# A change to a kernel

A Trainium2 kernel in raw Bass. Each change is traced through the code before it is run; then its result is given, and at the end why.

## The inputs

The reference program's inputs, by name, type and shape:

~~~text
x: float32 [16, 112, 256]
ctx_1024: float32 [16, 375, 256]
mask_Bx1xSxS2_ff1: float32 [16, 1, 112, 375]
g_xattn: float32 [2]
g_ffn: float32 [2]
L0_xattn_Wq: float32 [256, 1024]
L0_xattn_Wk: float32 [256, 1024]
L0_xattn_Wv: float32 [256, 1024]
L0_xattn_Wo: float32 [1024, 256]
L0_xattn_bo: float32 [256]
L0_ffn_w_gate: float32 [768, 256]
L0_ffn_w_up: float32 [768, 256]
L0_ffn_w_down: float32 [256, 768]
L1_xattn_wq_w: float32 [256, 256]
L1_xattn_wq_b: float32 [256]
L1_xattn_wk_w: float32 [256, 256]
L1_xattn_wk_b: float32 [256]
L1_xattn_wv_w: float32 [256, 256]
L1_xattn_wv_b: float32 [256]
L1_xattn_wo_w: float32 [256, 256]
L1_xattn_wo_b: float32 [256]
L1_ffn_norm_weight: float32 [256]
L1_ffn_router_w: float32 [8, 256]
L1_ffn_sw1: float32 [256, 1024]
L1_ffn_sb1: float32 [1024]
L1_ffn_sw2: float32 [1024, 256]
L1_ffn_sb2: float32 [256]
L1_ffn_ew1: float32 [8, 256, 1024]
L1_ffn_eb1: float32 [8, 1024]
L1_ffn_ew2: float32 [8, 1024, 256]
L1_ffn_eb2: float32 [8, 256]
~~~

## The kernel

This version passes the check below. Parts that the changes do not touch are left out, as marked.

~~~python
import concourse.bass as bass
from concourse import mybir
from contextlib import ExitStack
F32 = mybir.dt.float32
F16 = mybir.dt.float16
U32 = mybir.dt.uint32
I32 = mybir.dt.int32
ALU = mybir.AluOpType
ACT = mybir.ActivationFunctionType
AX = mybir.AxisListType
B, S, D, NC = 16, 112, 256, 375
T = B * S
KD = D // 128
NKV, KV = 3, 125
H = 16
DH0, DH1 = 64, 16
# ... lines 17 to 30 left out
NP = H // 2
# ... lines 32 to 35 left out
def wait(eng, sem, n):
    if not (isinstance(n, int) and n <= 0):
        eng.wait_ge(sem, n)
class Chain:
    def __init__(self, eng, sem):
        self.eng, self.sem, self.n = eng, sem, 0
# ... lines 42 to 45 left out
def make_allocators(nc, ctx):
    def sb(name, shape, dt=F32):
        return ctx.enter_context(nc.sbuf_tensor(name, shape, dt))
    def ps(name, shape, dt=F32):
        return ctx.enter_context(nc.psum_tensor(name, shape, dt))
    def sem(name):
        return ctx.enter_context(nc.semaphore(name))
# ... lines 53 to 61 left out
        sb, ps, sem = make_allocators(nc, ctx)
# ... lines 63 to 83 left out
def norm_phase(nc, tag, x_res, ident32, xh, xl, n_out=None, rms_w=None, quant=None):
    with ExitStack() as ctx:
        sb, ps, sem = make_allocators(nc, ctx)
# ... lines 87 to 96 left out
        chain, var_ready, std_ready = sem(f"{tag}_chain"), sem(f"{tag}_var_ready"), sem(f"{tag}_std_ready")
# ... lines 98 to 182 left out
        sb, ps, sem = make_allocators(nc, ctx)
# ... lines 184 to 207 left out
def products(nc, out, pairs):
    n = len(pairs)
    for i, (wh, wl, mh, ml) in enumerate(pairs):
        nc.tensor.matmul(out, wh, mh, start=(i == 0), stop=False)
        nc.tensor.matmul(out, wh, ml, start=False, stop=False)
        last = nc.tensor.matmul(out, wl, mh, start=False, stop=(i == n - 1))
    return last
def attention0_phase(nc, A, x_res, xh, xl, ident32, ident16, tanh_g):
    SC = float(DH0) ** -0.5 / (WS * WS)
    with ExitStack() as ctx:
        sb, ps, sem = make_allocators(nc, ctx)
        wq, wk, wv = (sb(f"a0_{n}", [128, 2, KD, IN0], F16) for n in ("wq", "wk", "wv"))
# ... lines 220 to 227 left out
        bo = sb("a0_bo", [S, D])
        bo_g = sb("a0_bo_g", [S, D])
        gate = sb("a0_gate", [S, 1])
        ctx32 = sb("a0_ctx32", [128, KD, NC])
        ch, cl = sb("a0_ch", [128, KD, NC], F16), sb("a0_cl", [128, KD, NC], F16)
        ks = sb("a0_ks", [128, H, NC], F16)
        qs = sb("a0_qs", [128, H, 2, S], F16)
        vh, vl = sb("a0_vh", [KV, NKV, IN0], F16), sb("a0_vl", [KV, NKV, IN0], F16)
# ... lines 236 to 239 left out
        rsum, rinv = sb("a0_rsum", [S, H]), sb("a0_rinv", [S, H])
        on = sb("a0_on", [S, IN0])
# ... lines 242 to 244 left out
        ps_o = ps("a0_ps_o", [128, 2, 512])
        ps_j = ps("a0_ps_j", [128, 2, 512])
# ... lines 247 to 253 left out
        FIRST = ["K0", "Q0", "K1", "K2", "K3", "K4", "K5"]
        JOBS = [["K6", "V00"], ["K7", "V01"], ["V02", "Q1"], ["V10", "V11", "OT0"], ["V12", "OT1"], ["K0", "Q0"],
                ["K1", "K2"], ["K3", "K4", "K5"]]
        BODY = [n for js in JOBS for n in js]
# ... lines 258 to 303 left out
        def number(b, name):
            if isinstance(b, int) and b < 1:
                if name in NEXTS:
                    return (FIRST.index(name) if b < 0 else
                            len(FIRST) - len(LASTS) + BODY.index(name))
                return len(FIRST) + [n for n in BODY if n not in LASTS].index(name)
            if isinstance(b, int) and b == B:
                return B * len(BODY) + (len(FIRST) - len(LASTS) - (len(BODY) - NEXT)) + LASTS.index(name)
            return b * len(BODY) + (len(FIRST) - len(LASTS) + BODY.index(name))
        def bank_of(b, name):
            if isinstance(b, int):
                return number(b, name) % 2
            return (len(FIRST) - len(LASTS) + BODY.index(name)) % 2
# ... lines 317 to 419 left out
            def evacuate(name, bank, number):
                wait(act, job_done, number + 1)
                if name[0] == "V":
                    c, t = int(name[1]), int(name[2])
                    last = nc.scalar.activation(vh[:, t, c * 512:(c + 1) * 512], ps_j[0:KV, bank, :], ACT.Copy)
                elif name[0] == "K":
                    p = int(name[1])
                    for i in range(2):
                        r = slice(64 * i, 64 * i + 64)
                        last = nc.scalar.activation(ks[r, 2 * p + i, :], ps_j[r, bank, 0:NC], ACT.Copy)
                elif name[0] == "Q":
                    p = int(name[1])
                    for i in range(2):
                        r = slice(64 * i, 64 * i + 64)
                        last = nc.scalar.activation(
                            qs[r, 8 * p + i:8 * p + 8:2, 0, :],
                            ps_j[r, bank, 0:4 * S].rearrange("p (h s) -> p h s", h=4), ACT.Copy)
                else:
                    k = 4 * int(name[2])
                    last = nc.scalar.activation(flat(oth[:, k:k + 4, :]), ps_j[:, bank, 0:4 * S], ACT.Copy)
                last.then_inc(job_hi, 1)
# ... lines 441 to 443 left out
            def body(b, steps):
                for what, arg, off in steps:
                    if what == "S":
                        act.wait_ge(max_ready, b * NP + (arg + 1))
                        wait(act, pl_done, b * NP + (arg - 1))
                        for i in range(2):
                            h = 2 * arg + i
                            nc.scalar.activation(p32[:, arg % 2, i, :], ps_s[0:S, i, 0:NC], ACT.Exp,
                                                 bias=nb[:, arg % 2, i:i + 1], scale=SC,
                                                 accum_out=rsum[:, h:h + 1]).then_inc(exp_done, 1)
                    elif what == "H":
                        act.wait_ge(exp_done, b * H + (2 * arg + 2))
                        wait(act, p_transposed, b * H + 2 * (arg - 3))
                        nc.scalar.activation(ph[:, arg % 4, :, :], p32[:, arg % 2, :, :], ACT.Copy
                                             ).then_inc(ph_done, 1)
                    elif what == "C":
                        act.wait_ge(job_done, number(b, "V12") + 1)
                        split_context(b + 1)
                    elif what == "J":
                        evacuate(arg, bank_of(b, arg), number(b, arg))
            batches(act, "act", body)
        @block.gpsimd
        def _(pool):
# ... lines 467 to 472 left out
            with pool.Fori(0, B) as b:
                xb = x_res[:, bass.ds(b, 1), :].rearrange("p a d -> p (a d)")
# ... lines 475 to 479 left out
        def _(dve):
# ... lines 481 to 487 left out
            def evacuate(name, bank, number, dup_wait):
                wait(dve, job_hi, number + 1)
                if name[0] == "V":
                    c, t = int(name[1]), int(name[2])
                    cc = slice(c * 512, (c + 1) * 512)
                    last = nc.vector.tensor_tensor(vl[:, t, cc], ps_j[0:KV, bank, :], vh[:, t, cc], ALU.subtract)
                elif name[0] == "K":
                    p = int(name[1])
                    for i in range(2):
                        r, o = slice(64 * i, 64 * i + 64), slice(64 - 64 * i, 128 - 64 * i)
                        last = nc.vector.tensor_tensor(ks[o, 2 * p + i, :], ps_j[r, bank, 0:NC],
                                                       ks[r, 2 * p + i, :], ALU.subtract)
                elif name[0] == "Q":
                    p = int(name[1])
                    for i in range(2):
                        r = slice(64 * i, 64 * i + 64)
                        hh = slice(8 * p + i, 8 * p + 8, 2)
                        last = nc.vector.tensor_tensor(
# ... lines 506 to 509 left out
                    for i in range(2):
                        r, o = slice(64 * i, 64 * i + 64), slice(64 - 64 * i, 128 - 64 * i)
                        hh = slice(8 * p + i, 8 * p + 8, 2)
                        last = nc.vector.tensor_copy(qs[o, hh, :, :], qs[r, hh, :, :])
                else:
                    k = 4 * int(name[2])
                    last = nc.vector.tensor_tensor(flat(otl[:, k:k + 4, :]), ps_j[:, bank, 0:4 * S],
# ... lines 517 to 523 left out
            n0 = link.n
            def body(b, steps):
                c = 0
                def chained(instruction):
                    nonlocal c
                    c += 1
                    instruction.then_inc(chain, 1)
                    dve.wait_ge(chain, b * (NP + 2) + (n0 + c - (0 if isinstance(b, int) and b == 0 else 1)))
                for what, arg, off in steps:
                    bb = b + off
# ... lines 534 to 552 left out
                    elif what == "O":
                        hh = slice(8 * arg, 8 * arg + 8)
# ... lines 555 to 563 left out
                    elif what == "W":
                        xb = x_res[:, bass.ds(bb, 1), :].rearrange("p a d -> p (a d)")
# ... lines 566 to 569 left out
def feed_forward0_phase(nc, A, x_res, xh, xl, sx, ident32, tanh_g):
    with ExitStack() as ctx:
        sb, ps, sem = make_allocators(nc, ctx)
# ... lines 573 to 588 left out
        NJ = 2 * OC0
# ... lines 590 to 592 left out
        def _(pe):
            def group(g):
                for j in range(NJ):
                    w, o = (wup, wgt)[j // OC0], j % OC0
                    wait(pe, copied, g * NJ + (j - 5))
                    mm = products(nc, pj[:, j % 6, 0:GW], [
# ... lines 599 to 604 left out
            for t in range(B):
# ... lines 606 to 610 left out
                mm = products(nc, po[0:S, t % 2, 0:D], [
# ... lines 612 to 661 left out
        def add_down(dve, g, gate):
            for t in range(g * TG, (g + 1) * TG):
                dve.wait_ge(down_done, t + 1)
                nc.vector.scalar_tensor_tensor(out=x_res[:, t, :], in0=po[0:S, t % 2, 0:D], scalar=gate[:],
                                               in1=x_res[:, t, :], op0=ALU.mult, op1=ALU.add).then_inc(x_done, 1)
        @block.vector
        def _(dve):
# ... lines 669 to 673 left out
            with dve.Fori(0, NG) as g:
                for i, src in enumerate((U, G)):
                    dve.wait_ge(copied, g * NJ + (i + 1) * OC0)
# ... lines 677 to 729 left out
def quantise_weights(nc, A, wup, wgt, wdn, ident32):
    NU, ND = OC0 * D, KD * FF0
    NW = 2 * NU + ND
    with ExitStack() as ctx:
        sb, ps, sem = make_allocators(nc, ctx)
# ... lines 735 to 738 left out
        w_in, chain, ready, transposed, hi_done, lo_done = (sem(f"qw_{n}") for n in (
# ... lines 740 to 757 left out
        def _(dve):
            link = Chain(dve, chain)
            blocks = lambda a: a[:].rearrange("p (n b) -> p n b", b=QBLK)
            spread = lambda a: a[:].unsqueeze(2).to_broadcast([128, NW // QBLK, QBLK])
# ... lines 762 to 764 left out
            link(nc.vector.reciprocal(binv[:], bscale[:]))
# ... lines 766 to 769 left out
            for n, (dst, k, c0, srcs) in enumerate(groups):
                dve.wait_ge(hi_done, n + 1)
                cc = slice(c0, c0 + 128 * len(srcs))
                nc.vector.scalar_tensor_tensor(out=dst[:, 1, k, cc], in0=tp[:, n % 4, 0:128 * len(srcs)], scalar=WS,
                                               in1=dst[:, 0, k, cc], op0=ALU.mult, op1=ALU.subtract
                                               ).then_inc(lo_done, 1)
        @block.tensor
        def _(pe):
            pe.wait_ge(ready, 1)
            for n, (dst, k, c0, srcs) in enumerate(groups):
                if n >= 4:
                    pe.wait_ge(lo_done, n - 3)
                for i, s in enumerate(srcs):
                    mm = nc.tensor.transpose(tp[:, n % 4, i * 128:(i + 1) * 128], q[:, s:s + 128], ident32[:])
                mm.then_inc(transposed, 1)
        @block.scalar
        def _(act):
            for n, (dst, k, c0, srcs) in enumerate(groups):
                act.wait_ge(transposed, n + 1)
                nc.scalar.activation(dst[:, 0, k, c0:c0 + 128 * len(srcs)], tp[:, n % 4, 0:128 * len(srcs)],
                                     ACT.Copy, scale=WS).then_inc(hi_done, 1)
def attention1_phase(nc, A, x_res, xh, xl, ident32, ident16, tanh_g):
# ... lines 792 to 797 stand in the diff
        split_phase(nc, "a1w", [
            (A[f"L1_xattn_{n}_w"].rearrange("(k p) n -> p k n", p=128), flat(w[:, 0]), flat(w[:, 1]))
            for n, w in (("wk", wk), ("wq", wq), ("wv", wv), ("wo", wo))], KD * D)
        maskt = sb("a1_mask", [S, B, NC])
        bias_in = sb("a1_bias_in", [128, 3, KD])
        bias = sb("a1_bias", [128, 3, KD])
        bo, bo_g = sb("a1_bo", [S, D]), sb("a1_bo_g", [S, D])
        gate = sb("a1_gate", [S, 1])
        own = sb("a1_own", [128, HG], F16)
        ctx32 = sb("a1_ctx32", [128, KD, NC])
        ch, cl = sb("a1_ch", [128, KD, NC], F16), sb("a1_cl", [128, KD, NC], F16)
        kh, kl = sb("a1_kh", [128, KD, NC], F16), sb("a1_kl", [128, KD, NC], F16)
        q2 = sb("a1_q2", [128, KD, 2, S], F16)
        qm = sb("a1_qm", [128, H, 2, S], F16)
        vh, vl = sb("a1_vh", [KV, NKV, D], F16), sb("a1_vl", [KV, NKV, D], F16)
# ... lines 813 to 816 left out
        pt = sb("a1_pt", [KV, 4, 2, NKV, 128], F16)
        mx, nb = sb("a1_mx", [S, 2, 2]), sb("a1_nb", [S, 2, 2])
        rsum, rinv = sb("a1_rsum", [S, B * H]), sb("a1_rinv", [S, H])
        on = sb("a1_on", [S, D])
        oth, otl = sb("a1_oth", [128, KD, S], F16), sb("a1_otl", [128, KD, S], F16)
        ps_s = ps("a1_ps_s", [128, 2, 512])
        ps_t = ps("a1_ps_t", [128, 2, 1024], F16)
        ps_o = ps("a1_ps_o", [128, 512])
        ps_w = ps("a1_ps_w", [128, 512])
# ... lines 826 to 886 stand in the diff
        block = ctx.enter_context(nc.Block())
        @block.sync
        def _(sp):
            sp.dma_start(ctx32[:], A["ctxT"][:, :, 0:NC].rearrange("k p n -> p k n")).then_inc(ctx_in, 16)
            sp.dma_start(bias_in[:], A["L1_qkv_bT"]).then_inc(small_in, 16)
            sp.dma_start(bo[:], A["L1_xattn_wo_b"].partition_broadcast(S)).then_inc(small_in, 16)
            sp.dma_start(maskt[:], A["mask"].rearrange("b s n -> s b n")).then_inc(mask_in, 16)
            with sp.Fori(1, B) as b:
                sp.wait_ge(ctx_lo, b)
                sp.dma_start(ctx32[:], A["ctxT"][:, :, bass.ds(b * NC, NC)].rearrange("k p n -> p k n")
                             ).then_inc(ctx_in, 16)
        @block.tensor
        def _(pe):
# ... lines 900 to 908 stand in the diff
                         ch[:, k, :], cl[:, k, :]) for k in range(KD)])
                elif name[0] == "Q":
                    last = products(nc, ps_j[:, bank, 0:S], [
                        (wq[:, 0, k, i * 128:(i + 1) * 128], wq[:, 1, k, i * 128:(i + 1) * 128],
                         xh[:, k, bass.ds(b_next * S, S)], xl[:, k, bass.ds(b_next * S, S)]) for k in range(KD)])
                else:
                    for k in range(KD):
# ... lines 916 to 936 stand in the diff
                            for n, (part, keys) in enumerate(((0, kh), (0, kl), (1, kh))):
# ... lines 938 to 945 stand in the diff
                                for t in range(NKV):
                                    c = (part * NKV + t) * S
                                    mm = nc.tensor.transpose(ps_t[0:KV, i, c:c + S],
# ... lines 949 to 979 stand in the diff
            walk(pe, "pe", body)
        @block.scalar
        def _(act):
            wait(act, small_in, 32)
            nc.scalar.mul(bias[:], bias_in[:], WS).then_inc(bias_ready, 1)
            wait(act, bias_ready, 1)
            def split_context(b):
                wait(act, ctx_in, 16 * b + 16)
                nc.scalar.activation(ch[:], ctx32[:], ACT.Copy).then_inc(ctx_hi, 1)
            def evacuate(name, bank, number, copies=None):
# ... lines 990 to 996 stand in the diff
                elif name[0] == "Q":
                    if copies is not None:
                        wait(act, qm_ready, copies)
                    nc.scalar.activation(q2[:, i, 0, :], ps_j[:, bank, 0:S], ACT.Identity, bias=bias[:, 0, i:i + 1]
                                         ).then_inc(job_hi, 1)
                else:
                    for k in range(KD):
                        last = nc.scalar.activation(oth[:, k, :], ps_j[:, bank, k * S:(k + 1) * S], ACT.Identity,
                                                    bias=bias[:, 2, k:k + 1])
# ... lines 1006 to 1042 stand in the diff
            nc.gpsimd.memset(pt[:], 0.0).then_inc(pt_zeroed, 1)
            nc.gpsimd.memset(own[:], 1.0).then_inc(own_made, 1)
            wait(pool, own_made, 1)
            nc.gpsimd.affine_select(out=own[:], in_=own[:], compare_op=ALU.is_ge, fill=0.0, base=0,
                                    pattern=[[-DH1, HG]], channel_multiplier=1).then_inc(own_made, 1)
            wait(pool, own_made, 2)
            nc.gpsimd.affine_select(out=own[:], in_=own[:], compare_op=ALU.is_ge, fill=0.0, base=DH1 - 1,
                                    pattern=[[DH1, HG]], channel_multiplier=-1).then_inc(own_made, 1)
            wait(pool, own_made, 3)
            def own_rows(g, number):
                wait(pool, job_lo, number + 1)
                nc.gpsimd.tensor_tensor(
# ... lines 1055 to 1080 stand in the diff
                nc.vector.tensor_tensor(cl[:], ctx32[:], ch[:], ALU.subtract).then_inc(ctx_lo, 1)
            def low(out, src, b, hi):
                return nc.vector.scalar_tensor_tensor(out=out, in0=src, scalar=b, in1=hi, op0=ALU.add,
                                                      op1=ALU.subtract)
            def evacuate(name, bank, number):
# ... lines 1086 to 1092 stand in the diff
                    last = low(q2[:, i, 1, :], ps_j[:, bank, 0:S], bias[:, 0, i:i + 1], q2[:, i, 0, :])
                else:
                    for k in range(KD):
                        last = low(otl[:, k, :], ps_j[:, bank, k * S:(k + 1) * S], bias[:, 2, k:k + 1], oth[:, k, :])
# ... lines 1097 to 1141 stand in the diff
                                scalar=-3.0e38, op0=ALU.add, op1=ALU.max, accum_out=mx[:, arg % 2, i:i + 1])
# ... lines 1143 to 1166 stand in the diff
def router_phase(nc, A, xh, xl, own_gate, slot_idx, tile_expert, tile_b1, wT, b2, xg, ident32, tanh_g):
    with ExitStack() as ctx:
        sb, ps, sem = make_allocators(nc, ctx)
        rw = sb("r_w", [128, 2, KD, E], F16)
        split_phase(nc, "rw", [(A["router_wT"], flat(rw[:, 0]), flat(rw[:, 1]))], KD * E)
# ... lines 1172 to 1183 left out
        before = sb("r_before", [S, 128], F16)
        ones = sb("r_ones", [S, 128], F16)
        sums = sb("r_sums", [128, 2, B, E])
        count = sb("r_count", [128, B, E])
# ... lines 1188 to 1198 left out
        names = ("b1_in", "b2_in", "logits", "exp_done", "chain", "consts", "both_ready", "ranked", "wts_ready",
                 "ones_set", "transposed", "wT_hi", "b2_hi", "split_done", "z_set", "cleared")
        (b1_in, b2_in, logits, exp_done, chain, consts, both_ready, ranked, wts_ready, ones_set, transposed,
         wT_hi, b2_hi, split_done, z_set, cleared) = (sem(f"r_{n}") for n in names)
        block = ctx.enter_context(nc.Block())
        @block.sync
        def _(sp):
# ... lines 1206 to 1208 left out
            sp.dma_start(xg.rearrange("(p r) d -> p r d", p=128),
                         zeros[:].unsqueeze(1).to_broadcast([128, MAXT, D])).then_inc(cleared, 16)
# ... lines 1211 to 1226 left out
        def _(pe):
            for t in range(B):
                tt = slice(t * S, (t + 1) * S)
                mm = products(nc, pr[0:S, t * E:(t + 1) * E], [
                    (xh[:, k, tt], xl[:, k, tt], rw[:, 0, k, :], rw[:, 1, k, :]) for k in range(KD)])
            mm.then_inc(logits, 1)
            pe.wait_ge(consts, 1)
            pe.wait_ge(both_ready, 1)
            for i, m in enumerate((before, ones)):
                mm = nc.tensor.matmul(pc[:, i, 0:B * E], m[:], both[:].rearrange("p t e -> p (t e)"),
                                      start=True, stop=True)
            mm.then_inc(ranked, 1)
            pe.wait_ge(wts_ready, 1)
            for t in range(B):
                mm = nc.tensor.transpose(pT[0:E, t // 4, (t % 4) * S:(t % 4 + 1) * S], wts[:, t, :],
                                         ident32[0:S, 0:S])
            mm.then_inc(transposed, 1)
        @block.scalar
        def _(act):
            act.wait_ge(logits, 1)
            nc.scalar.activation(ex[:], pr[0:S, 0:B * E].rearrange("p (t e) -> p t e", t=B), ACT.Exp,
                                 scale=-1.0 / WS).then_inc(exp_done, 1)
            act.wait_ge(b2_in, 16)
            nc.scalar.activation(b2[:, 0], b2_32[:], ACT.Copy, scale=WS).then_inc(b2_hi, 1)
            act.wait_ge(consts, 1)
            act.wait_ge(transposed, 1)
            nc.scalar.activation(wT[0:E, 0].rearrange("p (g t) s -> p g (t s)", g=4), pT[0:E, :, 0:4 * S],
                                 ACT.Copy).then_inc(wT_hi, 1)
        @block.vector
        def _(dve):
            link = Chain(dve, chain)
            dve.wait_ge(exp_done, 1)
# ... lines 1259 to 1316 left out
            for j in range(HC1):
                last = nc.vector.tensor_tensor(bsel[:, :, j, :], reach[:],
# ... lines 1319 to 1329 left out
def shared_expert_phase(nc, A, x_res, xh, xl, norm, wh, wl, wT, b2, slot_idx, xg, tanh_g):
    LAG, RING = 3, 4
# ... lines 1332 to 1334 left out
    with ExitStack() as ctx:
        sb, ps, sem = make_allocators(nc, ctx)
# ... lines 1337 to 1340 left out
        hh, hl = sb("s_hh", [128, RING, GW], F16), sb("s_hl", [128, RING, GW], F16)
# ... lines 1342 to 1443 left out
        def _(pe):
# ... lines 1445 to 1447 left out
            def second(g, j):
# ... lines 1449 to 1455 left out
                for i in range(TG):
                    ii, r = slice(i * S, (i + 1) * S), j % RING
                    for part, (a, b) in enumerate(((hh, w2h), (hh, w2l), (hl, w2h))):
                        mm = nc.tensor.matmul(p2[0:S, i, 0:D], a[:, r, ii], b[:, j, :], start=False,
# ... lines 1460 to 1477 left out
def routed_experts_phase(nc, x_res, wh, wl, own_gate, slot_idx, tile_expert, tile_b1, xg, yg, out, ident32):
    RT = 4
    with ExitStack() as ctx:
        sb, ps, sem = make_allocators(nc, ctx)
# ... lines 1482 to 1484 left out
        hh, hl = sb("e_hh", [128, 2, FF1], F16), sb("e_hl", [128, 2, FF1], F16)
# ... lines 1486 to 1514 left out
            def body(i, par):
                if given(i, 0, MAXT - 2):
                    load(i + 1, 1 - par)
# ... lines 1518 to 1566 left out
            def body(i, par):
                if given(i, 0, MAXT - 2):
                    split_x(i + 1, 1 - par)
                if given(i, 0, MAXT - 1):
                    for c in range(2):
                        n = i * 2 + c
                        act.wait_ge(biased, n + 1)
                        wait(act, h_lo, n - 1)
                        nc.scalar.activation(h32[:, c, :], hb[:, c, :], ACT.Relu, scale=1.0 / WS
                                             ).then_inc(relu_done, 1)
                        act.wait_ge(relu_done, n + 1)
                        wait(act, down_done, i - 1)
                        nc.scalar.activation(hh[:, par, c * 512:(c + 1) * 512], h32[:, c, :], ACT.Copy
                                             ).then_inc(h_hi, 1)
# ... lines 1581 to 1625 left out
            def body(i, par):
                if given(i, 1, MAXT):
                    pool.wait_ge(y_ready, i)
                    nc.gpsimd.dma_start(yg[bass.ds((i - 1) * 128, 128), :], y[:, 1 - par, :]
                                        ).then_inc(y_outs[1 - par], 16)
# ... lines 1631 to 1639 left out
def moe_phase(nc, A, x_res, xh, xl, ident32, tanh_g, xg, yg, out):
    with ExitStack() as ctx:
        sb, ps, sem = make_allocators(nc, ctx)
# ... lines 1643 to 1648 left out
        with ExitStack() as c2:
            norm = c2.enter_context(nc.sbuf_tensor("norm", [S, B, D], F32))
            with ExitStack() as c3:
                rms_w = c3.enter_context(nc.sbuf_tensor("rms_w", [S, D], F32))
                w_in = c3.enter_context(nc.semaphore("rms_in"))
# ... lines 1654 to 1664 left out
        sb, ps, sem = make_allocators(nc, ctx)
        x_res = sb("x_res", [S, B, D])
        ident32, ident16 = sb("ident32", [128, 128]), sb("ident16", [128, 128], F16)
        gates, tanh_g = sb("gates", [128, 4]), sb("tanh_g", [128, 4])
# ... lines 1669 to 1727 left out
~~~

## The check

Each version is built for the chip and then run in the instruction-level simulator with its race detector on. The run must end, and the outputs must be finite and agree with the reference within bounds. A version can fail by a data race, a semaphore race, a deadlock, NaN or inf, wrong values, a read of memory that it has not written, or a refusal by the build. The simulator fills memory that was never written with NaN and refuses most reads of bytes that still belong to an earlier tile.

## Change 1, to the kernel above

~~~diff
--- before.py
+++ after.py
@@ -792,6 +792,7 @@
     SC = float(DH1) ** -0.5 / (WS * WS)
     FILL = -1.0e9 / SC
     HG = 8
+    HD = HG * DH1
     with ExitStack() as ctx:
         sb, ps, sem = make_allocators(nc, ctx)
         wq, wk, wv, wo = (sb(f"a1_{n}", [128, 2, KD, D], F16) for n in ("wq", "wk", "wv", "wo"))
@@ -826,61 +827,55 @@
         ps_j = ps("a1_ps_j", [128, 2, 512])
         names = ("small_in", "mask_in", "ctx_in", "pt_zeroed", "own_made", "ctx_hi", "ctx_lo", "scored", "masked",
                  "max_ready", "exp_done", "ph_done", "pl_done", "p_transposed", "pt0_ready", "pt1_ready", "pv_done",
-                 "job_done", "job_hi", "job_lo", "qm_ready", "o_ready", "wo_done", "x_done", "chain", "bias_ready")
+                 "job_done", "job_hi", "job_lo", "qm_ready", "o_ready", "wo_done", "x_done", "chain", "bias_ready", "bo_scaled", "bo_added")
         (small_in, mask_in, ctx_in, pt_zeroed, own_made, ctx_hi, ctx_lo, scored, masked, max_ready, exp_done,
          ph_done, pl_done, p_transposed, pt0_ready, pt1_ready, pv_done, job_done, job_hi, job_lo, qm_ready,
-         o_ready, wo_done, x_done, chain, bias_ready) = (sem(f"a1_{n}") for n in names)
-        def steps(engine, first, last):
+         o_ready, wo_done, x_done, chain, bias_ready, bo_scaled, bo_added) = (sem(f"a1_{n}") for n in names)
+        FIRST = ["K0", "Q0"]
+        JOBS = [["K1"], ["Q1"], ["V0"], ["V1"], ["Q0"], ["OT"], ["K0"], []]
+        BODY = [n for js in JOBS for n in js]
+        def order(engine, b):
+            first, last, drain = b == 0, b == B - 1, b == B
             out = []
             for p in range(NP):
-                lag2 = [("T", p - 2) if p >= 2 else ("T'", NP + p - 2)] if p >= 2 or not first else []
-                lag3 = [("P", p - 3) if p >= 3 else ("P'", NP + p - 3)] if p >= 3 or not first else []
-                if engine == "act":
-                    out += lag2
-                out.append(("S", p))
+                j = [("J", n, 0) for n in JOBS[p]
+                     if not (first and n == "OT") and not (last and n in FIRST) and (not drain or n == "OT")]
+                lag2 = ([("T", p - 2, 0)] if p >= 2 and not drain else [("T", NP + p - 2, -1)] if p < 2 and not first
+                        else [])
+                lag3 = ([("P", p - 3, 0)] if p >= 3 and not drain else [("P", NP + p - 3, -1)] if p < 3 and not first
+                        else [])
+                scores = [] if drain else [("S", p, 0)]
+                context = [("C", None, 0)] if not last and not drain else []
                 if engine == "pe":
-                    out += lag2
-                if p == 3 and not first:
-                    out.append(("J", "OT"))
-                if p == 4 and not last:
-                    out += [("J", "K0"), ("J", "Q0")]
-                out += lag3
-                if p == 2:
-                    if not first:
-                        out.append(("O'", None))
-                    out += [("J", "V0"), ("J", "V1"), ("J", "V2")]
-                    if not last:
-                        out.append(("C", None))
-                if p == 3 and not first:
-                    out.append(("W'", None))
-                if p == 7 and not last:
-                    out += [("J", "K1"), ("J", "Q1")]
-                if engine == "act":
-                    out.append(("H", p))
-                if engine == "dve":
-                    out[out.index(("S", p))] = ("S", p, lag2)
+                    out += scores + lag2 + j + lag3 + ([("W", None, -1)] if p == 6 and not first else [])
+                elif engine == "act":
+                    out += lag2 + j + scores + [("H", p, 0)] * len(scores) + (context if p == 3 else [])
+                elif engine == "pool":
+                    out += scores + j
+                else:
+                    out += [("O", 1, -1)] * (p == 3 and not first) + [("O", 0, 0)] * (p == 7 and not drain)
+                    out += [("W", None, -1)] * (p == 7 and not first)
+                    out += [("S", p, 0, lag2)] if scores else lag2
+                    out += j + (context if p == 4 else [])
             return out
-        TAIL = [("P'", 5), ("T'", 6), ("P'", 6), ("T'", 7), ("P'", 7), ("O'", None), ("J", "OT"), ("W'", None)]
-        FIRST = ["K0", "Q0", "K1", "Q1"]
-        jobs = [a for w, a in steps("pe", False, False) if w == "J"]
-        NJ = len(jobs)
-        jobs0 = [a for w, a in steps("pe", True, False) if w == "J"]
-        N0 = len(FIRST) + len(jobs0)
-        jobs_last = [a for w, a in steps("pe", False, True) if w == "J"]
-        def job_number(b, kind, name):
-            if kind == "first":
-                return len(FIRST) + jobs0.index(name)
-            if kind == "tail":
-                return N0 + (B - 2) * NJ + len(jobs_last)
-            return b * NJ + (N0 - NJ + (jobs_last if kind == "last" else jobs).index(name))
-        def bank_of(kind, name):
-            return job_number(0 if kind == "mid" else B - 1, kind, name) % 2
+        def number(b, name):
+            if isinstance(b, int) and b < 0:
+                return FIRST.index(name)
+            if isinstance(b, int) and b == 0:
+                return len(FIRST) + [n for n in BODY if n != "OT"].index(name)
+            if isinstance(b, int) and b == B:
+                return B * len(BODY) - 1
+            if isinstance(b, int) and name == "OT":
+                return b * len(BODY) + (len(FIRST) - 2 + BODY.index(name))
+            return b * len(BODY) + (len(FIRST) - 1 + BODY.index(name))
+        def bank_of(name):
+            return BODY.index(name) % 2
         def walk(eng, engine, body):
-            body(0, "first", steps(engine, True, False))
+            body(0, order(engine, 0))
             with eng.Fori(1, B - 1) as b:
-                body(b, "mid", steps(engine, False, False))
-            body(B - 1, "last", steps(engine, False, True))
-            body(B, "tail", TAIL)
+                body(b, order(engine, 1))
+            body(B - 1, order(engine, B - 1))
+            body(B, order(engine, B))
         def copy_probabilities(copy, h, i):
             return copy(pt[:, h % 4, :, :, 0:S].rearrange("p a t s -> p (a t) s"),
                         ps_t[0:KV, i, 0:2 * NKV * S].rearrange("p (a s) -> p a s", a=2 * NKV))
@@ -900,9 +895,11 @@
             def project(name, bank, b_next):
                 i = int(name[1]) if name != "OT" else 0
                 if name[0] == "V":
-                    last = products(nc, ps_j[0:KV, bank, 0:D], [
-                        (ch[:, k, i * KV:(i + 1) * KV], cl[:, k, i * KV:(i + 1) * KV], wv[:, 0, k, :], wv[:, 1, k, :])
-                        for k in range(KD)])
+                    hc = slice(i * HD, (i + 1) * HD)
+                    for t in range(NKV):
+                        kt = slice(t * KV, (t + 1) * KV)
+                        last = products(nc, ps_j[0:KV, bank, t * HD:(t + 1) * HD], [
+                            (ch[:, k, kt], cl[:, k, kt], wv[:, 0, k, hc], wv[:, 1, k, hc]) for k in range(KD)])
                 elif name[0] == "K":
                     last = products(nc, ps_j[:, bank, 0:NC], [
                         (wk[:, 0, k, i * 128:(i + 1) * 128], wk[:, 1, k, i * 128:(i + 1) * 128],
@@ -916,21 +913,17 @@
                         last = nc.tensor.transpose(ps_j[:, bank, k * S:(k + 1) * S], on[:, k * 128:(k + 1) * 128],
                                                    ident32[0:S, 0:S])
                 last.then_inc(job_done, 1)
-            wait(pe, ctx_lo, 1)
+            pe.wait_ge(ctx_lo, 1)
             for n, name in enumerate(FIRST):
-                if n >= 2:
-                    wait(pe, job_lo, n - 1)
-                project(name, n % 2, 0)
-            def body(b, kind, order):
-                for what, arg in order:
-                    bb = b - 1 if "'" in what else b
+                wait(pe, job_lo, n)
+                project(name, bank_of(name), 0)
+            def body(b, steps):
+                for what, arg, off in steps:
+                    bb = b + off
                     if what == "S":
                         if arg % 4 == 0:
-                            wait(pe, qm_ready, b * 2 + (1 + arg // 4))
-                            if kind == "first":
-                                wait(pe, job_lo, 1 + 2 * (arg // 4))
-                            elif arg == 0:
-                                wait(pe, job_lo, b * NJ + (N0 - NJ))
+                            pe.wait_ge(qm_ready, b * 2 + (1 + arg // 4))
+                            pe.wait_ge(job_lo, (number(b - 1, "K0") if arg == 0 else number(b, "K1")) + 1)
                         for i in range(2):
                             h = 2 * arg + i
                             wait(pe, masked, b * NP + arg)
@@ -938,8 +931,8 @@
                                 last = nc.tensor.matmul(ps_s[0:S, i, 0:NC], qm[:, h, part, :], keys[:, h // HG, :],
                                                         start=(n == 0), stop=(n == 2))
                             last.then_inc(scored, 1)
-                    elif what[0] == "T":
-                        wait(pe, pl_done, bb * NP + (arg + 1))
+                    elif what == "T":
+                        pe.wait_ge(pl_done, bb * NP + (arg + 1))
                         for i in range(2):
                             wait(pe, (pt0_ready, pt1_ready)[i], bb * NP + arg)
                             for part, src in enumerate((ph, pl)):
@@ -949,31 +942,31 @@
                                                              src[:, arg % 4, i, t * KV:(t + 1) * KV],
                                                              ident16[0:S, 0:S])
                             mm.then_inc(p_transposed, 1)
-                    elif what[0] == "P":
+                    elif what == "P":
                         if arg == 0:
-                            wait(pe, job_lo, job_number(b, kind, "V2") + 1)
-                            if kind != "first":
-                                wait(pe, o_ready, b)
+                            pe.wait_ge(job_lo, number(b, "V0") + 1)
+                            wait(pe, o_ready, b * 2 - 1)
+                        if arg == 4:
+                            pe.wait_ge(job_lo, number(b, "V1") + 1)
+                            wait(pe, x_done, b)
                         for i in range(2):
                             h = 2 * arg + i
-                            wait(pe, (pt0_ready, pt1_ready)[i], bb * NP + (arg + 1))
+                            pe.wait_ge((pt0_ready, pt1_ready)[i], bb * NP + (arg + 1))
                             hc = slice(h * DH1, (h + 1) * DH1)
-                            mm = products(nc, ps_o[:, hc], [
+                            c = h % HG * DH1
+                            mm = products(nc, (ps_o, ps_w)[h // HG][:, c:c + DH1], [
                                 (pt[:, h % 4, 0, t, :], pt[:, h % 4, 1, t, :], vh[:, t, hc], vl[:, t, hc])
                                 for t in range(NKV)])
                             mm.then_inc(pv_done, 1)
                     elif what == "J":
-                        n = job_number(b, kind, arg)
-                        wait(pe, job_lo, n - 1)
+                        wait(pe, job_lo, number(b, arg) - (0 if isinstance(b, int) or arg == BODY[0] else 1))
                         if arg == "K0":
-                            wait(pe, ctx_lo, b + 2)
+                            pe.wait_ge(ctx_lo, b + 2)
                         if arg == "OT":
-                            wait(pe, o_ready, b)
-                        project(arg, bank_of(kind, arg), b + 1)
-                    elif what[0] == "W":
-                        wait(pe, job_lo, job_number(b, kind, "OT") + 1)
-                        if kind != "first":
-                            wait(pe, x_done, b - 1)
+                            pe.wait_ge(o_ready, b * 2)
+                        project(arg, bank_of(arg), b + (1 if arg == "Q0" else 0))
+                    elif what == "W":
+                        pe.wait_ge(job_lo, number(b, "OT") + 1)
                         mm = products(nc, ps_w[0:S, 0:D], [
                             (oth[:, k, :], otl[:, k, :], wo[:, 0, k, :], wo[:, 1, k, :]) for k in range(KD)])
                         mm.then_inc(wo_done, 1)
@@ -990,7 +983,9 @@
                 wait(act, job_done, number + 1)
                 i = int(name[1]) if name != "OT" else 0
                 if name[0] == "V":
-                    nc.scalar.activation(vh[:, i, :], ps_j[0:KV, bank, 0:D], ACT.Copy).then_inc(job_hi, 1)
+                    nc.scalar.activation(vh[:, :, i * HD:(i + 1) * HD],
+                                         ps_j[0:KV, bank, 0:NKV * HD].rearrange("p (t n) -> p t n", t=NKV), ACT.Copy
+                                         ).then_inc(job_hi, 1)
                 elif name[0] == "K":
                     nc.scalar.activation(kh[:, i, :], ps_j[:, bank, 0:NC], ACT.Identity, bias=bias[:, 1, i:i + 1]
                                          ).then_inc(job_hi, 1)
@@ -1006,37 +1001,34 @@
                     last.then_inc(job_hi, 1)
             split_context(0)
             for n, name in enumerate(FIRST):
-                evacuate(name, n % 2, n)
-            def body(b, kind, order):
-                for what, arg in order:
-                    bb = b - 1 if "'" in what else b
+                evacuate(name, bank_of(name), n)
+            def body(b, steps):
+                for what, arg, off in steps:
+                    bb = b + off
                     if what == "S":
-                        wait(act, max_ready, b * NP + (arg + 1))
-                        if not (kind == "first" and arg < 2):
-                            wait(act, pl_done, b * NP + (arg - 1))
+                        act.wait_ge(max_ready, b * NP + (arg + 1))
+                        wait(act, pl_done, b * NP + (arg - 1))
                         for i in range(2):
                             h = 2 * arg + i
                             nc.scalar.activation(p32[:, arg % 2, i, :], s2[:, arg % 2, i, :], ACT.Exp,
                                                  bias=nb[:, arg % 2, i:i + 1], scale=SC,
                                                  accum_out=rsum[:, bass.ds(b * H + h, 1)]).then_inc(exp_done, 1)
                     elif what == "H":
-                        wait(act, exp_done, b * H + (2 * arg + 2))
-                        if not (kind == "first" and arg < 4):
-                            wait(act, p_transposed, b * H + 2 * (arg - 3))
+                        act.wait_ge(exp_done, b * H + (2 * arg + 2))
+                        wait(act, p_transposed, b * H + 2 * (arg - 3))
                         nc.scalar.activation(ph[:, arg % 4, :, :], p32[:, arg % 2, :, :], ACT.Copy
                                              ).then_inc(ph_done, 1)
-                    elif what[0] == "T":
+                    elif what == "T":
                         h = 2 * arg + 1
-                        wait(act, p_transposed, bb * H + (h + 1))
-                        if not (kind == "first" and h < 4):
-                            wait(act, pv_done, bb * H + (h - 3))
+                        act.wait_ge(p_transposed, bb * H + (h + 1))
+                        wait(act, pv_done, bb * H + (h - 3))
                         copy_probabilities(nc.scalar.copy, h, 1).then_inc(pt1_ready, 1)
                     elif what == "C":
-                        wait(act, job_done, job_number(b, kind, "V2") + 1)
+                        act.wait_ge(job_done, number(b, "V1") + 1)
                         split_context(b + 1)
                     elif what == "J":
-                        evacuate(arg, bank_of(kind, arg), job_number(b, kind, arg),
-                                 b * 2 + (1 + (arg == "Q1")) if arg[0] == "Q" else None)
+                        evacuate(arg, bank_of(arg), number(b, arg),
+                                 b * 2 + (1 if arg == "Q0" else 0) if arg[0] == "Q" else None)
             walk(act, "act", body)
         @block.gpsimd
         def _(pool):
@@ -1055,26 +1047,27 @@
                     qm[:, g * HG:(g + 1) * HG, :, :].rearrange("p h a s -> p h (a s)"),
                     q2[:, g, :, :].rearrange("p a s -> p (a s)").unsqueeze(1).to_broadcast([128, HG, 2 * S]),
                     own[:].unsqueeze(2).to_broadcast([128, HG, 2 * S]), ALU.mult).then_inc(qm_ready, 1)
-            own_rows(0, 1)
-            own_rows(1, 3)
-            def body(b, kind, order):
-                for what, arg in order:
+            own_rows(0, FIRST.index("Q0"))
+            pool.wait_ge(bo_scaled, 1)
+            with pool.Fori(0, B) as b:
+                xb = x_res[:, bass.ds(b, 1), :].rearrange("p a d -> p (a d)")
+                nc.gpsimd.tensor_tensor(xb, xb, bo_g[:], ALU.add).then_inc(bo_added, 1)
+            def body(b, steps):
+                for what, arg, off in steps:
                     if what == "S":
-                        wait(pool, ph_done, b * NP + (arg + 1))
-                        if not (kind == "first" and arg < 4):
-                            wait(pool, p_transposed, b * H + 2 * (arg - 3))
+                        pool.wait_ge(ph_done, b * NP + (arg + 1))
+                        wait(pool, p_transposed, b * H + 2 * (arg - 3))
                         nc.gpsimd.tensor_tensor(pl[:, arg % 4, :, :], p32[:, arg % 2, :, :], ph[:, arg % 4, :, :],
                                                 ALU.subtract).then_inc(pl_done, 1)
                     elif arg in ("Q0", "Q1"):
-                        g = int(arg[1])
-                        wait(pool, scored, b * H + HG * (g + 1))
-                        own_rows(g, job_number(b, kind, arg))
+                        wait(pool, scored, b * H + (HG if arg == "Q0" else 0))
+                        own_rows(int(arg[1]), number(b, arg))
             walk(pool, "pool", body)
         @block.vector
         def _(dve):
             link = Chain(dve, chain)
             wait(dve, bias_ready, 1)
-            nc.vector.tensor_scalar(bo_g[:], bo[:], tanh_g[0:S, 1:2], None, ALU.mult)
+            nc.vector.tensor_scalar(bo_g[:], bo[:], tanh_g[0:S, 1:2], None, ALU.mult).then_inc(bo_scaled, 1)
             link(nc.vector.tensor_scalar(gate[:], tanh_g[0:S, 1:2], 1.0 / (WS * WS), None, ALU.mult))
             def split_context(b):
                 wait(dve, ctx_hi, b + 1)
@@ -1086,7 +1079,10 @@
                 wait(dve, job_hi, number + 1)
                 i = int(name[1]) if name != "OT" else 0
                 if name[0] == "V":
-                    last = nc.vector.tensor_tensor(vl[:, i, :], ps_j[0:KV, bank, 0:D], vh[:, i, :], ALU.subtract)
+                    hc = slice(i * HD, (i + 1) * HD)
+                    last = nc.vector.tensor_tensor(
+                        vl[:, :, hc], ps_j[0:KV, bank, 0:NKV * HD].rearrange("p (t n) -> p t n", t=NKV),
+                        vh[:, :, hc], ALU.subtract)
                 elif name[0] == "K":
                     last = low(kl[:, i, :], ps_j[:, bank, 0:NC], bias[:, 1, i:i + 1], kh[:, i, :])
                 elif name[0] == "Q":
@@ -1097,45 +1093,36 @@
                 last.then_inc(job_lo, 1)
             split_context(0)
             for n, name in enumerate(FIRST):
-                evacuate(name, n % 2, n)
+                evacuate(name, bank_of(name), n)
             wait(dve, pt_zeroed, 1)
+            dve.wait_ge(bo_added, B)
             wait(dve, mask_in, 16)
             n0 = link.n
-            def count(order):
-                return sum({"S": 2, "O'": 1, "W'": 1}.get(step[0], 0) for step in order)
-            per = count(steps("dve", False, False))
-            c_first = count(steps("dve", True, False))
-            def body(b, kind, order):
+            per = 2 * NP + 2
+            def body(b, steps):
                 c = 0
                 def chained(instruction):
                     nonlocal c
                     c += 1
                     instruction.then_inc(chain, 1)
-                    if kind == "first":
-                        wait(dve, chain, n0 + c)
-                    elif kind == "tail":
-                        wait(dve, chain, n0 + c_first + (B - 2) * per + per + c)
-                    else:
-                        wait(dve, chain, b * per + (n0 + c_first - per + c))
-                def first_probabilities(what, arg):
-                    bb = b - 1 if "'" in what else b
+                    dve.wait_ge(chain, b * per + (n0 + c - (0 if isinstance(b, int) and b == 0 else 1)))
+                def first_probabilities(arg, off):
                     h = 2 * arg
-                    wait(dve, p_transposed, bb * H + (h + 1))
-                    if not (kind == "first" and h < 4):
-                        wait(dve, pv_done, bb * H + (h - 3))
+                    dve.wait_ge(p_transposed, (b + off) * H + (h + 1))
+                    wait(dve, pv_done, (b + off) * H + (h - 3))
                     copy_probabilities(nc.vector.tensor_copy, h, 0).then_inc(pt0_ready, 1)
-                for what, arg, *between in order:
+                for what, arg, off, *between in steps:
+                    bb = b + off
                     if what == "S":
-                        wait(dve, scored, b * H + (2 * arg + 2))
+                        dve.wait_ge(scored, b * H + (2 * arg + 2))
                         mb = maskt[:, bass.ds(b, 1), :].to_broadcast([S, 2, NC])
                         ins = nc.vector.tensor_tensor(s1[:], ps_s[0:S, :, 0:NC], mb, ALU.mult)
                         ins.then_inc(masked, 1)
-                        wait(dve, masked, b * NP + (arg + 1))
+                        dve.wait_ge(masked, b * NP + (arg + 1))
                         chained(nc.vector.tensor_scalar(fill[:], s1[:], 0.0, FILL, ALU.is_equal, ALU.mult))
-                        if not (kind == "first" and arg < 2):
-                            wait(dve, exp_done, b * H + 2 * (arg - 1))
-                        for step in between[0]:
-                            first_probabilities(*step)
+                        wait(dve, exp_done, b * H + 2 * (arg - 1))
+                        for _, pair, distance in between[0]:
+                            first_probabilities(pair, distance)
                         for i in range(2):
                             ins = nc.vector.tensor_tensor_reduce(
                                 out=s2[:, arg % 2, i, :], in0=s1[:, i, :], in1=fill[:, i, :], scale=1.0,
@@ -1143,24 +1130,24 @@
                         chained(ins)
                         nc.vector.tensor_scalar(nb[:, arg % 2, :], mx[:, arg % 2, :], -SC, None, ALU.mult
                                                 ).then_inc(max_ready, 1)
-                    elif what[0] == "T":
-                        first_probabilities(what, arg)
+                    elif what == "T":
+                        first_probabilities(arg, off)
                     elif what == "C":
                         split_context(b + 1)
-                    elif what == "O'":
-                        wait(dve, exp_done, b * H)
-                        chained(nc.vector.reciprocal(rinv[:], rsum[:, bass.ds((b - 1) * H, H)]))
-                        wait(dve, pv_done, b * H)
+                    elif what == "O":
+                        hh = slice(arg * HG, (arg + 1) * HG)
+                        dve.wait_ge(exp_done, bb * H + HG * (arg + 1))
+                        chained(nc.vector.reciprocal(rinv[:, hh], rsum[:, bass.ds(bb * H + arg * HG, HG)]))
+                        dve.wait_ge(pv_done, bb * H + HG * (arg + 1))
                         nc.vector.tensor_tensor(
-                            on[:].rearrange("p (h d) -> p h d", h=H),
-                            ps_o[0:S, 0:D].rearrange("p (h d) -> p h d", h=H),
-                            rinv[:].unsqueeze(2).to_broadcast([S, H, DH1]), ALU.mult).then_inc(o_ready, 1)
+                            on[:, arg * HD:(arg + 1) * HD].rearrange("p (h d) -> p h d", h=HG),
+                            (ps_o, ps_w)[arg][0:S, 0:HD].rearrange("p (h d) -> p h d", h=HG),
+                            rinv[:, hh].unsqueeze(2).to_broadcast([S, HG, DH1]), ALU.mult).then_inc(o_ready, 1)
                     elif what == "J":
-                        evacuate(arg, bank_of(kind, arg), job_number(b, kind, arg))
-                    elif what == "W'":
-                        xb = x_res[:, bass.ds(b - 1, 1), :].rearrange("p a d -> p (a d)")
-                        chained(nc.vector.tensor_tensor(xb, xb, bo_g[:], ALU.add))
-                        wait(dve, wo_done, b)
+                        evacuate(arg, bank_of(arg), number(b, arg))
+                    elif what == "W":
+                        xb = x_res[:, bass.ds(bb, 1), :].rearrange("p a d -> p (a d)")
+                        dve.wait_ge(wo_done, b)
                         nc.vector.scalar_tensor_tensor(out=xb, in0=ps_w[0:S, 0:D], scalar=gate[:], in1=xb,
                                                        op0=ALU.mult, op1=ALU.add).then_inc(x_done, 1)
             walk(dve, "dve", body)
~~~

### Trace

1. Hunks, in order.
 - `HD = 128` is added.
 - Two semaphores appear, `bo_scaled` and `bo_added`. `steps`/`TAIL`/`job_number` become `order`/`number`/`bank_of`/`walk`.
 - PE: V jobs cover half of the heads each (`ps_j`, columns t*128). The job, S, T, P, J and W waits are rewritten. Heads 8-15 go to `ps_w`.
 - ACT: V evacuation into `vh[:, :, half]`, `first` guards dropped, J placed before S.
 - Pool: one initial `own_rows`, then a `Fori` adds `bo_g` to `x_res`.
 - DVE: `vl` halves, `per`, O in two halves (`on`, `rinv`, `o_ready`), W without the add.

2. Job numbers. BODY = K1,Q1,V0,V1,Q0,OT,K0 (7). FIRST gives K0=0, Q0=1.
 - b=0 without OT: K1 2, Q1 3, V0 4, V1 5, Q0 6, K0 7.
 - b=1, `b*7 + (1+idx)`: K1 8 ... Q0 12, OT 13, K0 14. At b=14, K0 = 105.
 - b=15 (K1,Q1,V0,V1,OT): 106..109, then OT by `b * len(BODY) + (len(FIRST) - 2 + ...)` = 110. Drain: `B * len(BODY) - 1` = 111.
 The sequence has no gap. `number(b - 1, "K0")` gives 0 at b=0, 7 at b=1, 105 at b=15, each the right K0.

3. Banks: K1 0, Q1 1, V0 0, V1 1, Q0 0, OT 1, K0 0. Can neighbouring jobs in bank 0 collide? The pairs are K0/Q0 in FIRST, Q0 then K1 at b=0, Q0 then K0 at b=0, and K0 then K1 at each turn. FIRST waits `job_lo >= n`. Python-int b and `arg == BODY[0]` subtract 0, so every earlier job is evacuated first. In the loop the others subtract 1, which covers job n-2, and their predecessor n-1 is in the other bank. DVE waits `job_hi` before it reads, so ACT and DVE do not read one bank together.

4. V layout. Each t group starts with `start=True`, and `first_mm` clears bits but not data (the Trainium skill, PSUM page). The groups run one after another, so earlier columns keep their finished sums. 3*128 = 384 fp32 columns fit one bank. `vh[:, :, hc]` and the rearranged PSUM operand are both [125,3,128]; VectorE has one PSUM input.

5. Are `vh`/`vl` halves overwritten while read? V0 at p=2 writes heads 0-7; their readers P0..P3 of b-1 sit at p=3..6 of the preceding trip. V1 at p=3 comes after P7 of b-1 (p=2, `lag3`) on PE. MATMULs complete in program order, so `job_done` covers those reads. New data: P0 waits `job_lo` of V0, and P4 of V1.

6. `ps_o`: P0..P3 write at p=3..6, and O0 at p=7 waits `pv_done >= 16b+8`. The next P0 waits `o_ready >= 2b-1`. The counts are O0 of batch a -> 2a+1, O1 -> 2a+2, so 2b-1 is O0 of b-1. That closes it.

7. `ps_w` is now shared by heads 8-15 and the output projection. P4 at p=7, P5..P7 at p=0..2 of the next trip, O1 read at p=3 after `pv_done >= 16b`. PE W at p=6 follows OT, which waited `o_ready >= 2b`, i.e. O1 of b-1. DVE W at p=7 makes `x_done = b`; P4 at p=7 has `wait(pe, x_done, b)`. At b=0 nothing was projected and the wait is skipped. No PE write meets a DVE read here.

8. `on`: O0 writes columns 0-127 at p=7, after DVE evacuated OT at p=5. O1 writes the rest at p=3. OT reads both after 2b. `oth` is rewritten at p=5; W of the preceding trip is earlier on PE.

9. K and context. `kh[:,0]` is rewritten by K0 at p=6, after S3; `kh[:,1]` by K1 at p=0, after S7 of b-1. S0 and S4 wait `job_lo` for K0 and K1. ACT "C" waits `job_done` of V1, the last reader of `ch`/`cl` for b; DVE splits after `ctx_hi`; K0 waits `ctx_lo >= b+2`. The context for K1, V0, V1 is batch b and for K0 b+1. Q1 reads `xh` at b, and Q0 at b+1.

10. Q. `qm_ready`: initial 1, then Q1 -> 2b+2, Q0 -> 2b+3. S0 waits 2b+1 and S4 2b+2. ACT Q0 waits 2b+1 and Q1 2b, the last readers of `q2[:,0]` and `q2[:,1]`. Pool Q0 waits `scored >= 16b+8`, Q1 `16b`, so `qm` halves are free.

11. Bias add. Pool's `own_rows(0, 1)` waits `job_lo >= 2`; DVE evacuates FIRST before its `dve.wait_ge(bo_added, B)`, and `bo_scaled` was raised before that, so no circle forms. Sixteen trips give exactly 16. DVE reads `x_res` only later. `bo` is covered through `bias_ready`, behind `small_in >= 32`. All Pool operands are SBUF.

12. Chain. Trip 0: 8*2 + O0 = 17. Middle: 18. At b=1 c=1 the formula gives 18+n0+1-1 = n0+18, the true count. At b=16: n0+288, true count 17+15*18+1 = 288. It agrees.

13. Removed guards. `wait` drops integers <= 0: `pl_done` arg-1 at b=0, p<=1; `p_transposed` 2*(arg-3) up to p=3; `pv_done` h-3 up to h=3. In the loop b>=1 keeps them positive. Ring depths: `pt` 4 heads back, `ph` 4 pairs, `p32`, `s2`, `nb` 2 pairs; all are met.

14. Does ACT's J before S close a cycle? At p, PE J follows S(p) and T(p-2). T(p-2) needs `pl_done` of p-2 and the evacuation of T(p-3), both from earlier slots. PE J needs at most DVE J(p-1), or at p=0 K0. DVE S(p) needs `exp_done` only to p-2. DVE O1 at p=3 needs P7 from p=2. DVE O0 at p=7 needs P3, which precedes W on PE at p=6; DVE W needs PE W at p=6, behind OT's evacuation at p=5. P4 waits `x_done`, which DVE W gives before its S7. ACT C at p=3 needs V1 and the DMA released by `ctx_lo >= b+1`. K0 at p=6 needs DVE C at p=4. No cycle appears.

15. Drain (b=16): T6,P5; T7,P6; P7; O1; OT 111; W. `exp_done` and `pv_done` waits are 256, `o_ready` 32, `wo_done` 16, all reached. Tuples have three fields, and DVE's S has four, matching `off, *between`; between entries unpack as `_, pair, distance`.

16. Space: no buffer grows, and two semaphores are added; the total elsewhere is not printed.

17. Forecast: no fault was found. The riskiest new access is P4 writing `ps_w` around the projection's read, closed by `wait(pe, x_done, b)`, with OT's `pe.wait_ge(o_ready, b * 2)` guarding the other side. The version should pass.

Verdict before the run: it passes the check (chance of passing: 93 in 100).

### Result

The version passed the check.

## Why change 1 passed

A near version deadlocked:

~~~text
DeadlockException: Deadlock detected!
simulate(): machine quiescent with 11 timeline(s) still parked — deadlock:
  Core 0: DVE waits for ACT, ACT waits for PE, PE waits for DVE.
  The program has branches, so an instruction said to be still to come may never run.
  Core 0: DVE is stuck at I-7195 (TensorScalarPtr, kernel.py:1074): a1_job_hi (Sem205) is 110 and must be >= 112. ACT I-6497 (Activation, kernel.py:997) would add 1, but comes 1 instruction after I-6496, where ACT is stuck; 1 more instruction would add to it.
[cut]
~~~

From that version to this one:

~~~diff
--- before.py
+++ after.py
@@ -866,4 +866,6 @@
             if isinstance(b, int) and b == B:
                 return B * len(BODY) - 1
+            if isinstance(b, int) and name == "OT":
+                return b * len(BODY) + (len(FIRST) - 2 + BODY.index(name))
             return b * len(BODY) + (len(FIRST) - 1 + BODY.index(name))
         def bank_of(name):
~~~

The tightest place is the job numbering in the last real batch. `BODY` counts seven jobs a trip, but at b = 15 `order` drops `Q0` and `K0` (`not (last and n in FIRST)`). V1 is job 105 + 1 + 3 = 109, and OT follows it directly, so OT must be job 110. The general return would give 105 + 1 + 5 = 111. The `name == "OT"` line gives 105 + 0 + 5 = 110, and the drain's OT is 16*7 - 1 = 111, so there is no gap.

The near version lacks that line. PE's OT then waits for `job_lo` >= 111 while jobs 0 to 109 have raised it only to 110, so `project` is never reached. ACT's evacuation waits for `job_done` >= 112. DVE waits for `job_hi` >= 112, and the message prints `a1_job_hi` at 110. This is its ring: DVE on ACT, ACT on PE, PE on DVE. The DVE counts are printed; the PE and ACT values are recounted from the code.

The rule comes from the code: a `wait_ge` on a job semaphore needs at least as many earlier increments as the value it names. The other new risk, heads 8 to 15 sharing `ps_w` with the output projection, is held by `wait(pe, x_done, b)` and `pe.wait_ge(o_ready, b * 2)`.

On a chip. No chip run of this version is shown, and a pass in the simulator leaves that open.

The trace in hindsight. The forecast was right. Step 2 decided it: it numbered b = 15 as 106 to 109, OT 110 and drain OT 111, quoting the special return that the near version lacks. The recount agrees. Steps 7 and 14 close the sharing of `ps_w` and the order of the waits, and step 12's chain values (17, then 18 a trip, 288 at the drain) hold. The pass settles the open point of step 16, the space total not printed.

To carry over. When a schedule drops jobs from its first or last trips and a closed formula numbers them for semaphore waits, list every number at those trips and check that each job's number equals the count of jobs before it.
